# A change to a kernel

A Trainium2 kernel in raw Bass. Each change is traced through the code before it is run; then its result is given, and at the end why.

## The inputs

From the reference program:

~~~python
kernel_name = 'mk_perceiver_d1_seqx_r4_d71b80'
~~~

The reference program's inputs, by name, type and shape:

~~~text
x: float32 [1, 128, 256]
ctx_1024: float32 [1, 12544, 256]
L0_xattn_w_sim: float32 [768]
L0_xattn_b_sim: float32 [1]
L0_xattn_W_qv: float32 [1024, 256]
L0_xattn_b_qv: float32 [256]
L0_attn_Wq: float32 [256, 256]
L0_attn_bq: float32 [256]
L0_attn_Wk: float32 [256, 256]
L0_attn_bk: float32 [256]
L0_attn_Wv: float32 [256, 256]
L0_attn_bv: float32 [256]
L0_attn_Wo: float32 [256, 256]
L0_attn_bo: float32 [256]
L0_ffn_W_r: float32 [256, 256]
L0_ffn_W_k: float32 [256, 256]
L0_ffn_W_v: float32 [256, 256]
L0_ffn_mu_r: float32 [256]
L0_ffn_mu_k: float32 [256]
~~~

## The kernel

This version passes the check below. Parts that the changes do not touch are left out, as marked.

~~~python
from contextlib import ExitStack
import numpy as np
import concourse.bass as bass
from concourse import mybir
P = 128
F32 = mybir.dt.float32
F32R = mybir.dt.float32r
BF16 = mybir.dt.bfloat16
ALU = mybir.AluOpType
ACT = mybir.ActivationFunctionType
AX_X = mybir.AxisListType.X
L = 128
D = 256
DH = D // P
HEADS = 16
HEAD_D = D // HEADS
S = 12544
TILES = 4
CHUNK = TILES * P
FULL = S // CHUNK
LAST_TILES = (S - FULL * CHUNK) // P
CHUNKS = FULL + 1
ITEM = CHUNK * DH
PAIRS = FULL // 2
GROUPS = PAIRS + 1
EXPS = 2 + PAIRS
RING = 10
PAIR_BUFS = 4
TURNED_BUFS = 4
LATE = CHUNKS - 2
EPS = 1e-5
WARM_START, WARM_MAX, WARM_NORM_1, WARM_COPY, WARM_NORM_2, WARM_SHIFT = 9, 6, 2, 2, 8, 4
WARM_Q, WARM_HEADS = 2, 2
FAR_BELOW = 3.0e38
WB_QV = 0
WB_Q = 4 * DH
WB_K = WB_Q + DH
WB_V = WB_K + DH
WB_O = WB_V + DH
WB_FK = WB_O + DH
WB_FR = WB_FK + DH
WB_FV = WB_FR + DH
WB = WB_FV + DH
VC_W1, VC_W2, VC_W3, VC_MUR, VC_MUK = (DH * n for n in range(5))
BR_QV, BR_O, BR_Q, BR_K, BR_V, BR_SIM = (D * n for n in range(6))
BR = 5 * D + 1
C_MASK, C_COS, C_SIN, C_ALL = 0, P, P + D, P + 2 * D
def build(nc, x, keys_in, keys_last_in, rows_in, rows_last_in, weights_in, vec_in, bias_in, const_in, out):
    keys_full = keys_in.rearrange("(k p) n -> k p n", p=P)
    rows_full = rows_in.rearrange("(k p) n -> k p n", p=P)
    def tiles_of(k):
        return LAST_TILES if k == CHUNKS - 1 else TILES
    def width_of(k):
        return tiles_of(k) * P
    def is_native(k):
        return k % 4 == 0
    native_before = [sum(is_native(j) for j in range(k)) for k in range(CHUNKS + 1)]
    split_before = [k - native_before[k] for k in range(CHUNKS + 1)]
    KEY_SPLITS = split_before[CHUNKS]
    def group_of(k):
        return k // 2
    def exp_of(k):
        return k if k < 2 else 2 + (k - 2) // 2
    def exp_columns(e):
        first = e if e < 2 else 2 + 2 * (e - 2)
        last = first if e < 2 else min(first + 1, CHUNKS - 1)
        return first * CHUNK, last * CHUNK + width_of(last)
    with ExitStack() as stack:
        def sb(name, shape, dt=F32):
            return stack.enter_context(nc.sbuf_tensor(name, shape, dt))
        def ps(name, shape, dt=F32):
            return stack.enter_context(nc.psum_tensor(name, shape, dt))
        def sem(name):
            return stack.enter_context(nc.semaphore(name))
# ... lines 75 to 83 left out
        bias = sb("bias", [1, BR])
        x_sb = sb("x_sb", [P, D])
        raw = sb("raw", [P, RING, ITEM])
        pair = sb("pair", [P, PAIR_BUFS, 2, ITEM], F32R)
        neg_scores = sb("neg_scores", [P, S])
        turned_high = sb("turned_high", [P, TURNED_BUFS, CHUNK], F32R)
        turned_low = sb("turned_low", [P, TURNED_BUFS, CHUNK], F32R)
        neg_max = sb("neg_max", [P, GROUPS + 1])
        row_sum = sb("row_sum", [P, EXPS])
        low_part = sb("low_part", [P, D])
        acc = sb("acc", [P, D])
# ... lines 95 to 101 left out
        normed_t = sb("normed_t", [P, 2, DH, P])
# ... lines 103 to 107 left out
        sim_max = sb("sim_max", [P, 1])
# ... lines 109 to 112 left out
        hc_hat_t = sb("hc_hat_t", [P, DH, P])
        total_inv = sb("total_inv", [P, 1])
        hq = sb("hq", [P, D])
        hq_t = sb("hq_t", [P, DH, P])
        h_hq_t = sb("h_hq_t", [P, DH, P])
        x1 = sb("x1", [P, D])
        with_cos = sb("with_cos", [P, 2, D])
        with_sin = sb("with_sin", [P, 2, D])
        rotated = sb("rotated", [P, 2, D])
        v = sb("v", [P, D])
        q_rot_t = sb("q_rot_t", [P, DH, P])
        kv = sb("kv", [P, DH, P])
        heads_t = sb("heads_t", [P, DH, P])
        x2 = sb("x2", [P, D])
        shifted = sb("shifted", [P, DH, P + 1])
        step_t = sb("step_t", [P, DH, P])
        xk_t = sb("xk_t", [P, DH, P])
        xr_t = sb("xr_t", [P, DH, P])
        k_relu = sb("k_relu", [P, DH, P])
        k_act = sb("k_act", [P, DH, P])
        gate = sb("gate", [P, D])
        mixed_out = sb("mixed_out", [P, D])
        x3 = sb("x3", [P, D])
        scores_ps = ps("scores_ps", [P, 3, 2 * CHUNK])
        mixed_ps = ps("mixed_ps", [P, CHUNK])
        side_ps = ps("side_ps", [P, CHUNK])
        banks = [scores_ps[:, g, h * CHUNK:(h + 1) * CHUNK] for g in range(3) for h in range(2)]
        probs_turned_ps = banks[0:TURNED_BUFS]
        late_ps = banks[4][:, 0:D]
        batt_ps = banks[5]
        hw1_ps = side_ps[:, D:D + 1]
        hcq_ps = side_ps[:, 0:D]
        turn_ps = banks[0][:, 0:D].rearrange("p (a l) -> p a l", a=DH)
        tail_idle_ps = banks[1]
# ... lines 147 to 159 left out
        w_qv_loaded = sem("w_qv_loaded")
# ... lines 161 to 180 left out
        high_done = sem("high_done")
        pool_high_done = sem("pool_high_done")
        low_done = sem("low_done")
        pair_used = sem("pair_used")
        native_done = sem("native_done")
        max_done = sem("max_done")
        exp_done = sem("exp_done")
        probs_turned_done = sem("probs_turned_done")
        probs_high_done = sem("probs_high_done")
        probs_low_done = sem("probs_low_done")
# ... lines 191 to 193 left out
        hw1_done = sem("hw1_done")
        sim_max_done = sem("sim_max_done")
# ... lines 196 to 201 left out
        hc_hat_done = sem("hc_hat_done")
# ... lines 203 to 235 left out
        block = stack.enter_context(nc.Block())
        def slot(item):
            return item % RING
        def loads(item):
            return 16 * (item // RING + 1)
        def keys_part(buf, k, a):
            return buf[:, a * width_of(k):(a + 1) * width_of(k)]
        def rows_tile(buf, t):
            return buf[:, t * D:(t + 1) * D]
        @block.sync
        def _(sp):
            def wait_for_slot(item):
                before = item - RING
                if before < 0:
                    return
                if before >= CHUNKS:
                    sp.wait_ge(low_done, KEY_SPLITS + before - CHUNKS + 1)
                elif is_native(before):
                    sp.wait_ge(native_done, native_before[before] + 1)
                else:
                    sp.wait_ge(low_done, split_before[before] + 1)
            sp.dma_start(x_sb[:, :], x).then_inc(x_loaded, 16)
            for k in range(CHUNKS):
                wait_for_slot(k)
                src = keys_full[k] if k < FULL else keys_last_in
                sp.dma_start(raw[:, slot(k), 0:width_of(k) * DH], src).then_inc(loaded[slot(k)], 16)
            blocks_in = weights_in.rearrange("p (b n) -> p b n", b=WB)
            for k in range(CHUNKS):
                item = CHUNKS + k
                wait_for_slot(item)
                src = rows_full[k] if k < FULL else rows_last_in
                sp.dma_start(raw[:, slot(item), 0:tiles_of(k) * D], src).then_inc(loaded[slot(item)], 16)
                if k == 5:
                    sp.dma_start(w[:, 0:WB_Q, :], blocks_in[:, 0:WB_Q, :]).then_inc(w_qv_loaded, 16)
                if k == 12:
                    sp.dma_start(w[:, WB_Q:WB, :], blocks_in[:, WB_Q:WB, :]).then_inc(w_loaded, 16)
                    sp.dma_start(const[:, :], const_in).then_inc(const_loaded, 16)
            sp.wait_ge(x3_done, DH)
            sp.dma_start(out, x3[:, :]).then_inc(out_stored, 16)
            sp.wait_ge(out_stored, 16)
        @block.gpsimd
        def _(pool):
            nc.gpsimd.memset(minus_half[:, :], -0.5).then_inc(minus_half_set, 1)
            nc.gpsimd.memset(ident[:, :], 0.0).then_inc(ident_zeroed, 1)
            pool.wait_ge(ident_zeroed, 1)
            nc.gpsimd.affine_select(out=ident[:, :], in_=ident[:, :], compare_op=ALU.not_equal, fill=1.0, base=0,
                                    pattern=[[-1, P]], channel_multiplier=1).then_inc(ident_done, 1)
            nc.gpsimd.memset(shifted[:, :, 0:1], 0.0).then_inc(shift_zeroed, 1)
            pool.wait_ge(minus_half_set, 1)
            def power(n):
                pool.wait_ge(var_done, n + 1)
                nc.gpsimd.tensor_tensor(out=ln_rstd[:, n:n + 1], in0=ln_var[:, n:n + 1], in1=minus_half[:, :],
                                        op=ALU.pow).then_inc(rstd_done, 1)
            power(0)
            for k in range(FULL):
                item, use = CHUNKS + k, KEY_SPLITS + k
                pool.wait_ge(loaded[slot(item)], loads(item))
                pool.wait_ge(pair_used, use - PAIR_BUFS + 1)
                nc.gpsimd.tensor_copy(out=pair[:, use % PAIR_BUFS, 0, 2 * D:4 * D], in_=raw[:, slot(item), 2 * D:4 * D])\
                    .then_inc(pool_high_done, 1)
            power(1)
            power(2)
        @block.scalar
        def _(act):
            act.wait_ge(minus_half_set, 1)
            nc.scalar.activation(warm[:, :], minus_half[:, :], ACT.Exp)
            act.dma_start(vec[:, :], vec_in).then_inc(vec_loaded, 16)
            act.dma_start(bias[:, :], bias_in).then_inc(bias_loaded, 16)
            def take_high(item, use, columns):
                act.wait_ge(loaded[slot(item)], loads(item))
                if use >= PAIR_BUFS:
                    act.wait_ge(pair_used, use - PAIR_BUFS + 1)
                nc.scalar.activation(pair[:, use % PAIR_BUFS, 0, 0:columns], raw[:, slot(item), 0:columns], ACT.Copy)\
                    .then_inc(high_done, 1)
            def keys_high(k):
                take_high(k, split_before[k], width_of(k) * DH)
            def rows_high(k):
                take_high(CHUNKS + k, KEY_SPLITS + k, 2 * D)
            def exps(e):
                first, last = exp_columns(e)
                nc.scalar.activation(neg_scores[:, first:last], neg_scores[:, first:last], ACT.Exp,
                                     bias=neg_max[:, GROUPS:GROUPS + 1], scale=-1.0,
                                     accum_out=row_sum[:, e:e + 1]).then_inc(exp_done, 1)
            def probs_high(k):
                act.wait_ge(probs_turned_done, k + 1)
                if k >= TURNED_BUFS:
                    act.wait_ge(pair_used, KEY_SPLITS + k - TURNED_BUFS + 1)
                nc.scalar.activation(turned_high[:, k % TURNED_BUFS, 0:width_of(k)],
                                     probs_turned_ps[k % TURNED_BUFS][:, 0:width_of(k)], ACT.Copy)\
                    .then_inc(probs_high_done, 1)
            keys_high(1)
            act.wait_ge(q_done, 1)
            nc.scalar.activation(q_high[:, :, :], q_t[:, :, :], ACT.Copy).then_inc(q_high_done, 1)
            nc.scalar.activation(normed_t[:, 0, :, :], side_ps[:, 0:D].rearrange("p (a l) -> p a l", a=DH),
                                 ACT.Copy).then_inc(normed_t_done, 1)
            for k in range(2, CHUNKS):
                if not is_native(k):
                    keys_high(k)
            rows_high(0)
            rows_high(1)
            act.wait_ge(max_done, GROUPS + 1)
            exps(0)
            exps(1)
            probs_high(0)
            exps(2)
            probs_high(1)
            rows_high(2)
            rows_high(3)
            for k in range(2, CHUNKS):
                if k % 2 == 0 and k + 2 < CHUNKS:
                    exps(exp_of(k + 2))
                probs_high(k)
                if k == 4:
                    act.wait_ge(batt_max_done, 1)
                    nc.scalar.activation(batt[:, :], sim_max[:, :], ACT.Exp, bias=batt_neg_max[:, :])\
                        .then_inc(batt_done, 1)
                if k == 8:
                    act.wait_ge(hc_bar_scaled, 1)
                    for a in range(DH):
                        nc.scalar.activation(hc_hat_t[:, a, :], normed_t[:, 0, a, :], ACT.Identity,
                                             scale=hc_bar[:, a:a + 1]).then_inc(hc_hat_done, 1)
                if k + 2 < CHUNKS:
                    rows_high(k + 2)
            act.wait_ge(pair_used, KEY_SPLITS + LATE)
            act.wait_ge(total_inv_done, 1)
            nc.scalar.activation(low_part[:, :], mixed_ps[:, D:2 * D], ACT.Copy, scale=total_inv[:, :])\
                .then_inc(low_part_done, 1)
            nc.scalar.activation(sigmoid_warm[:, :], minus_half[:, :], ACT.Sigmoid)
            act.wait_ge(hq_turned, 1)
            nc.scalar.activation(hq_t[:, :, :], turn_ps, ACT.Copy).then_inc(hq_t_done, 1)
            act.wait_ge(normed_done, 2)
            nc.scalar.activation(x1[:, :], hcq_ps, ACT.Copy).then_inc(x1_done, 1)
            act.wait_ge(normed_turned, 2)
            nc.scalar.activation(normed_t[:, 1, :, :], turn_ps, ACT.Copy).then_inc(normed_t_done, 1)
            act.wait_ge(v_projected, 1)
            nc.scalar.activation(v[:, :], v_ps, ACT.Copy).then_inc(v_done, 1)
            act.wait_ge(q_rot_turned, 1)
            nc.scalar.activation(q_rot_t[:, :, :], turn_ps, ACT.Copy).then_inc(q_rot_t_done, 1)
            act.wait_ge(heads_done, 1)
            nc.scalar.activation(heads_t[:, :, :], heads_ps, ACT.Copy).then_inc(heads_copied, 1)
            act.wait_ge(normed_done, 3)
            nc.scalar.activation(x2[:, :], x2_ps, ACT.Copy).then_inc(x2_done, 1)
            act.wait_ge(shift_zeroed, 1)
            act.wait_ge(normed_turned, 3)
            for a in range(DH):
                nc.scalar.activation(shifted[:, a, 1:P + 1], turn_ps[:, a, :], ACT.Copy).then_inc(shifted_done, 1)
            for b in range(DH):
                act.wait_ge(k_projected, b + 1)
                nc.scalar.activation(k_relu[:, b, :], k_t_ps[b], ACT.Relu).then_inc(k_relu_done, 1)
            act.wait_ge(r_projected, 1)
            nc.scalar.activation(gate[:, :], r_ps, ACT.Sigmoid).then_inc(gate_done, 1)
        @block.vector
        def _(dve):
            def layer_norm(n, source):
                nc.vector.bn_stats(ln_six[:, n, :], source).then_inc(stats_done, 1)
                dve.wait_ge(stats_done, n + 1)
                nc.vector.bn_aggr(ln_mv[:, n, :], ln_six[:, n, :]).then_inc(mv_done, 1)
                dve.wait_ge(mv_done, n + 1)
                nc.vector.tensor_scalar_add(ln_var[:, n:n + 1], ln_mv[:, n, 1:2], EPS).then_inc(var_done, 1)
                dve.wait_ge(rstd_done, n + 1)
                nc.vector.tensor_scalar(normed[:, n, :], source, ln_mv[:, n, 0:1], ln_rstd[:, n:n + 1],
                                        ALU.subtract, ALU.mult).then_inc(normed_done, 1)
            def take_low(item, use, columns):
                dve.wait_ge(high_done, use + 1)
                nc.vector.tensor_tensor(out=pair[:, use % PAIR_BUFS, 1, 0:columns], in0=raw[:, slot(item), 0:columns],
                                        in1=pair[:, use % PAIR_BUFS, 0, 0:columns].bitcast(F32), op=ALU.subtract)\
                    .then_inc(low_done, 1)
            def keys_low(k):
                take_low(k, split_before[k], width_of(k) * DH)
            def rows_low(k):
                if k < FULL:
                    dve.wait_ge(pool_high_done, k + 1)
                take_low(CHUNKS + k, KEY_SPLITS + k, tiles_of(k) * D)
            def running_max(g):
                last = min(2 * g + 1, CHUNKS - 1)
                first_col, last_col = 2 * g * CHUNK, last * CHUNK + width_of(last)
                if is_native(last):
                    dve.wait_ge(native_done, native_before[last + 1])
                else:
                    dve.wait_ge(pair_used, split_before[last + 1])
                dve.wait_ge(max_done, g + 1)
                nc.vector.tensor_scalar(neg_scores[:, first_col:last_col], scores_ps[:, g % 3, 0:last_col - first_col],
                                        -1.0, neg_max[:, g:g + 1], ALU.mult, ALU.min,
                                        accum_out=neg_max[:, g + 1:g + 2]).then_inc(max_done, 1)
            def probs_low(k):
                dve.wait_ge(probs_high_done, k + 1)
                nc.vector.tensor_tensor(out=turned_low[:, k % TURNED_BUFS, 0:width_of(k)],
                                        in0=probs_turned_ps[k % TURNED_BUFS][:, 0:width_of(k)],
                                        in1=turned_high[:, k % TURNED_BUFS, 0:width_of(k)].bitcast(F32),
                                        op=ALU.subtract).then_inc(probs_low_done, 1)
            nc.vector.memset(idle[:, :], 0.0).then_inc(idle_zeroed, 1)
            nc.vector.memset(neg_max[:, 0:1], FAR_BELOW).then_inc(max_done, 1)
            nc.vector.memset(ones[:, :], 1.0).then_inc(ones_set, 1)
            dve.wait_ge(x_loaded, 16)
# ... lines 430 to 438 left out
            nc.vector.tensor_tensor(out=q_low[:, :, :], in0=q_t[:, :, :], in1=q_high[:, :, :].bitcast(F32),
                                    op=ALU.subtract).then_inc(q_low_done, 1)
            keys_low(1)
            for g in range(GROUPS):
                for k in (2 * g + 2, 2 * g + 3):
                    if k < CHUNKS and not is_native(k):
                        keys_low(k)
                running_max(g)
            dve.wait_ge(hw1_done, 1)
            dve.wait_ge(max_done, GROUPS + 1)
            nc.vector.tensor_tensor(out=sim_max[:, :], in0=hw1_ps, in1=neg_max[:, GROUPS:GROUPS + 1],
                                    op=ALU.subtract).then_inc(sim_max_done, 1)
            rows_low(0)
            rows_low(1)
            probs_low(0)
            probs_low(1)
            rows_low(2)
            rows_low(3)
            for k in range(2, CHUNKS):
                if k == 3:
                    dve.wait_ge(sim_max_spread, 1)
                    nc.vector.tensor_reduce(batt_neg_max[:, :], batt_ps[:, 0:P], axis=AX_X, op=ALU.max,
                                            negate=True).then_inc(batt_max_done, 1)
                if k == 7:
                    dve.wait_ge(hc_bar_done, 1)
# ... lines 464 to 467 left out
                if k == CHUNKS - 2:
                    dve.wait_ge(exp_done, EXPS)
                    nc.vector.tensor_reduce(total[:, :], row_sum[:, :], axis=AX_X, op=ALU.add).then_inc(total_done, 1)
                    dve.wait_ge(total_done, 1)
                    nc.vector.reciprocal(total_inv[:, :], total[:, :]).then_inc(total_inv_done, 1)
                probs_low(k)
                if k + 2 < CHUNKS:
                    rows_low(k + 2)
            dve.wait_ge(total_inv_done, 1)
            dve.wait_ge(low_part_done, 1)
            nc.vector.scalar_tensor_tensor(acc[:, :], mixed_ps[:, 0:D], total_inv[:, :], low_part[:, :],
                                           ALU.mult, ALU.add).then_inc(acc_done, 1)
            dve.wait_ge(acc_done, 1)
            dve.wait_ge(pair_used, KEY_SPLITS + CHUNKS)
            nc.vector.scalar_tensor_tensor(hq[:, :], late_ps, total_inv[:, :], acc[:, :],
                                           ALU.mult, ALU.add).then_inc(hq_done, 1)
            dve.wait_ge(hq_t_done, 1)
            nc.vector.tensor_tensor(out=h_hq_t[:, :, :], in0=normed_t[:, 0, :, :], in1=hq_t[:, :, :],
                                    op=ALU.mult).then_inc(h_hq_done, 1)
            dve.wait_ge(hcq_done, 1)
            layer_norm(1, hcq_ps)
# ... lines 489 to 510 left out
            for mixed_t, col, done in ((xk_t, VC_MUK, xk_done), (xr_t, VC_MUR, xr_done)):
                for a in range(DH):
                    dve.wait_ge(step_done, a + 1)
                    nc.vector.scalar_tensor_tensor(mixed_t[:, a, :], step_t[:, a, :], vec[:, col + a:col + a + 1],
                                                   shifted[:, a, 0:P], ALU.mult, ALU.add).then_inc(done, 1)
            for b in range(DH):
                dve.wait_ge(k_relu_done, b + 1)
# ... lines 518 to 520 left out
            for c in range(DH):
                dve.wait_ge(mix_done, c + 1)
                nc.vector.tensor_tensor(out=mixed_out[:, c * P:(c + 1) * P], in0=mix_ps[c],
                                        in1=gate[:, c * P:(c + 1) * P], op=ALU.mult).then_inc(mixed_out_done, 1)
            dve.wait_ge(x2_done, 1)
            for c in range(DH):
# ... lines 527 to 530 left out
        def _(pe):
            def keep_warm(n, where):
                for _ in range(n):
                    nc.tensor.matmul(where, idle[:, 0:P], idle[:, :], start=True, stop=True)
            def turn_square(source):
                for a in range(DH):
                    last = nc.tensor.transpose(turn_ps[:, a, :], source[:, a * P:(a + 1) * P], ident[:, :])
                return last
            def add_bias(out_ps, col, start=True):
                nc.tensor.matmul(out_ps, ones[0:1, :], bias[0:1, col:col + D], start=start, stop=False)
            def scores(k):
                width = width_of(k)
                at = (k % 2) * CHUNK
                out_ps = scores_ps[:, group_of(k) % 3, at:at + width]
                if group_of(k) >= 3 and k % 2 == 0:
                    pe.wait_ge(max_done, group_of(k) - 3 + 2)
                if is_native(k):
                    pe.wait_ge(loaded[slot(k)], loads(k))
                    for a in range(DH):
                        last = nc.tensor.matmul(out_ps, q_t[:, a, :], keys_part(raw[:, slot(k), :], k, a),
                                                start=(a == 0), stop=(a == DH - 1))
                    last.then_inc(native_done, 1)
                    return
                use = split_before[k]
                high, low = pair[:, use % PAIR_BUFS, 0, :], pair[:, use % PAIR_BUFS, 1, :]
                pe.wait_ge(high_done, use + 1)
                for a in range(DH):
                    nc.tensor.matmul(out_ps, q_high[:, a, :], keys_part(high, k, a), start=(a == 0), stop=False)
                for a in range(DH):
                    nc.tensor.matmul(out_ps, q_low[:, a, :], keys_part(high, k, a), start=False, stop=False)
                pe.wait_ge(low_done, use + 1)
                for a in range(DH):
                    last = nc.tensor.matmul(out_ps, q_high[:, a, :], keys_part(low, k, a), start=False,
                                            stop=(a == DH - 1))
                last.then_inc(pair_used, 1)
            def turn_probs(k):
                pe.wait_ge(exp_done, exp_of(k) + 1)
                if k >= TURNED_BUFS:
                    pe.wait_ge(probs_low_done, k - TURNED_BUFS + 1)
                for t in range(tiles_of(k)):
                    col = k * CHUNK + t * P
                    last = nc.tensor.transpose(probs_turned_ps[k % TURNED_BUFS][:, t * P:(t + 1) * P],
                                               neg_scores[:, col:col + P], ident[:, :])
                last.then_inc(probs_turned_done, 1)
            def mix(k):
                use = KEY_SPLITS + k
                both = pair[:, use % PAIR_BUFS, :, :]
                high = pair[:, use % PAIR_BUFS, 0, :]
                low = pair[:, use % PAIR_BUFS, 1, :]
                pe.wait_ge(low_done, use + 1)
                pe.wait_ge(probs_low_done, k + 1)
                for t in range(tiles_of(k)):
                    probs_high = turned_high[:, k % TURNED_BUFS, t * P:(t + 1) * P]
                    probs_low = turned_low[:, k % TURNED_BUFS, t * P:(t + 1) * P]
                    end = t == tiles_of(k) - 1
                    if k < LATE:
                        nc.tensor.matmul(mixed_ps[:, :].rearrange("p (h d) -> p h d", h=2), probs_high,
                                         both[:, :, t * D:(t + 1) * D], start=(k == 0 and t == 0), stop=False)
                        last = nc.tensor.matmul(mixed_ps[:, 0:D], probs_low, rows_tile(high, t), start=False,
                                                stop=(k == LATE - 1 and end))
                    else:
                        nc.tensor.matmul(late_ps, probs_high, rows_tile(high, t), start=(k == LATE and t == 0),
                                         stop=False)
                        nc.tensor.matmul(late_ps, probs_high, rows_tile(low, t), start=False, stop=False)
                        last = nc.tensor.matmul(late_ps, probs_low, rows_tile(high, t), start=False,
                                                stop=(k == CHUNKS - 1 and end))
                last.then_inc(pair_used, 1)
            def features(kind, source, halves=range(DH), start=False, stop=False):
                for a in halves:
                    last = nc.tensor.matmul(hcq_ps, source[:, a, :], w[:, WB_QV + kind * DH + a, :],
                                            start=start and a == 0, stop=stop and a == DH - 1)
                return last
# ... lines 603 to 616 left out
            pe.wait_ge(vec_loaded, 16)
            pe.wait_ge(bias_loaded, 16)
            pe.wait_ge(normed_t_done, 1)
            for a in range(DH):
                nc.tensor.matmul(hw1_ps, normed_t[:, 0, a, :], vec[:, VC_W1 + a:VC_W1 + a + 1],
                                 start=(a == 0), stop=False)
            nc.tensor.matmul(hw1_ps, ones[0:1, :], bias[0:1, BR_SIM:BR_SIM + 1],
                             start=False, stop=True).then_inc(hw1_done, 1)
            keep_warm(WARM_MAX, mixed_ps[:, :])
            turn_probs(0)
            turn_probs(1)
            mix(0)
            turn_probs(2)
            turn_probs(3)
            mix(1)
            for k in range(2, CHUNKS):
                if k + 2 < CHUNKS:
                    turn_probs(k + 2)
                if k == 2:
                    pe.wait_ge(sim_max_done, 1)
                    nc.tensor.matmul(batt_ps[:, 0:P], sim_max[:, 0:1].to_broadcast([P, P]), ident[:, :],
                                     start=True, stop=True).then_inc(sim_max_spread, 1)
                if k == 6:
                    pe.wait_ge(batt_done, 1)
# ... lines 641 to 643 left out
                    nc.tensor.matmul(batt_ps[:, DH:DH + 1], ones[:, :], batt[:, :], start=True, stop=True)\
                        .then_inc(hc_bar_done, 1)
                if k == 10:
                    pe.wait_ge(w_qv_loaded, 16)
                    features(0, normed_t[:, 0, :, :], start=True)
                    add_bias(hcq_ps, BR_QV, start=False)
                    nc.tensor.matmul(hcq_ps, ident[:, :], x_sb[:, :], start=False, stop=False)
                    pe.wait_ge(hc_hat_done, DH)
                    features(3, hc_hat_t)
                mix(k)
            pe.wait_ge(hq_done, 1)
            turn_square(hq).then_inc(hq_turned, 1)
            pe.wait_ge(hq_t_done, 1)
            features(1, hq_t)
            pe.wait_ge(h_hq_done, 1)
            features(2, h_hq_t, stop=True).then_inc(hcq_done, 1)
            for out_ps, col in ((q_ps, BR_Q), (k_ps, BR_K), (v_ps, BR_V), (x2_ps, BR_O)):
                add_bias(out_ps, col)
# ... lines 662 to 716 left out
def constants():
    c = np.zeros((P, C_ALL), np.float32)
    head = np.arange(P) // HEAD_D
    c[:, C_MASK:C_MASK + P] = (head[:, None] == head[None, :]) * np.float32(HEAD_D ** -0.5)
    power = np.arange(0, HEAD_D, 2).astype(np.float64)
    freqs = np.where(power < 10, 10000.0 ** -power, 0.0).astype(np.float32)
    angles = np.arange(L, dtype=np.float32)[:, None] * freqs[None, :]
    cos, sin = np.cos(angles), np.sin(angles)
    c[:, C_COS:C_COS + D] = np.tile(np.repeat(cos, 2, axis=1), (1, HEADS))
    c[:, C_SIN:C_SIN + D] = np.tile(np.stack([-sin, sin], axis=-1).reshape(L, HEAD_D), (1, HEADS))
    return c
def kernel(**inputs):
# ... lines 729 to 731 left out
    def blocks(m):
        return [m[i:i + P] for i in range(0, m.shape[0], P)]
# ... lines 734 to 738 left out
    at = FULL * CHUNK
# ... lines 740 to 753 left out
    args = [nc.dram_tensor(name, value.shape, F32, kind="ExternalInput").ap() for name, value in arrays.items()]
    out = nc.dram_tensor("out_dram", (L, D), F32, kind="ExternalOutput").ap()
# ... lines 756 to 759 left out
~~~

## The check

Each version is built for the chip and then run in the instruction-level simulator with its race detector on. The run must end, and the outputs must be finite and agree with the reference within bounds. A version can fail by a data race, a semaphore race, a deadlock, NaN or inf, wrong values, a read of memory that it has not written, or a refusal by the build. The simulator fills memory that was never written with NaN and refuses most reads of bytes that still belong to an earlier tile.

## Change 1, to the kernel above

~~~diff
--- before.py
+++ after.py
@@ -22,14 +22,12 @@
 CHUNKS = FULL + 1
 ITEM = CHUNK * DH
 PAIRS = FULL // 2
-GROUPS = PAIRS + 1
-EXPS = 2 + PAIRS
-RING = 10
-PAIR_BUFS = 4
+RING = 8
+PAIR_BUFS = 6
 TURNED_BUFS = 4
 LATE = CHUNKS - 2
 EPS = 1e-5
-WARM_START, WARM_MAX, WARM_NORM_1, WARM_COPY, WARM_NORM_2, WARM_SHIFT = 9, 6, 2, 2, 8, 4
+WARM_START, WARM_NORM_1, WARM_COPY, WARM_NORM_2, WARM_SHIFT = 9, 2, 2, 8, 4
 WARM_Q, WARM_HEADS = 2, 2
 FAR_BELOW = 3.0e38
 WB_QV = 0
@@ -53,18 +51,27 @@
     def width_of(k):
         return tiles_of(k) * P
     def is_native(k):
-        return k % 4 == 0
+        return k % 8 == 0
     native_before = [sum(is_native(j) for j in range(k)) for k in range(CHUNKS + 1)]
     split_before = [k - native_before[k] for k in range(CHUNKS + 1)]
+    split_chunks = [k for k in range(CHUNKS) if not is_native(k)]
     KEY_SPLITS = split_before[CHUNKS]
-    def group_of(k):
-        return k // 2
-    def exp_of(k):
-        return k if k < 2 else 2 + (k - 2) // 2
-    def exp_columns(e):
-        first = e if e < 2 else 2 + 2 * (e - 2)
-        last = first if e < 2 else min(first + 1, CHUNKS - 1)
-        return first * CHUNK, last * CHUNK + width_of(last)
+    USES = KEY_SPLITS + CHUNKS
+    pool_low_uses = [split_before[k] for k in range(CHUNKS) if k % 4 == 3] + [KEY_SPLITS, KEY_SPLITS + 1]
+    pool_lows_before = [sum(u < use for u in pool_low_uses) for use in range(USES + 1)]
+    dve_lows_before = [use - pool_lows_before[use] for use in range(USES + 1)]
+    WHOLE_HIGHS = 3
+    evictions = [(k, k + 1) for k in range(0, CHUNKS - 3, 2)] + [(k,) for k in range(CHUNKS - 3, CHUNKS)]
+    EVICTIONS = len(evictions)
+    eviction_of = {k: e for e, chunks in enumerate(evictions) for k in chunks}
+    exp_columns = [(0, CHUNK // 2), (CHUNK // 2, CHUNK), (CHUNK, 2 * CHUNK)] \
+        + [(k * CHUNK, min((k + 2) * CHUNK, S)) for k in range(2, CHUNKS, 2)]
+    EXPS = len(exp_columns)
+    parts = [(0, 0, 2), (0, 2, 4)] + [(k, 0, tiles_of(k)) for k in range(1, CHUNKS)]
+    part_exp = [0, 1, 2] + [3 + (k - 2) // 2 for k in range(2, CHUNKS)]
+    parts_through = [sum(k <= j for k, _, _ in parts) for j in range(CHUNKS)]
+    def parts_of(k):
+        return [p for p, part in enumerate(parts) if part[0] == k]
     with ExitStack() as stack:
         def sb(name, shape, dt=F32):
             return stack.enter_context(nc.sbuf_tensor(name, shape, dt))
@@ -88,7 +95,7 @@
         neg_scores = sb("neg_scores", [P, S])
         turned_high = sb("turned_high", [P, TURNED_BUFS, CHUNK], F32R)
         turned_low = sb("turned_low", [P, TURNED_BUFS, CHUNK], F32R)
-        neg_max = sb("neg_max", [P, GROUPS + 1])
+        neg_max = sb("neg_max", [P, EVICTIONS + 1])
         row_sum = sb("row_sum", [P, EXPS])
         low_part = sb("low_part", [P, D])
         acc = sb("acc", [P, D])
@@ -116,8 +123,10 @@
         hq_t = sb("hq_t", [P, DH, P])
         h_hq_t = sb("h_hq_t", [P, DH, P])
         x1 = sb("x1", [P, D])
-        with_cos = sb("with_cos", [P, 2, D])
-        with_sin = sb("with_sin", [P, 2, D])
+        def over_scores(at, a, n):
+            return neg_scores[:, at:at + a * n].rearrange("p (a n) -> p a n", a=a)
+        with_cos = over_scores(0, 2, D)
+        with_sin = over_scores(2 * D, 2, D)
         rotated = sb("rotated", [P, 2, D])
         v = sb("v", [P, D])
         q_rot_t = sb("q_rot_t", [P, DH, P])
@@ -125,11 +134,11 @@
         heads_t = sb("heads_t", [P, DH, P])
         x2 = sb("x2", [P, D])
         shifted = sb("shifted", [P, DH, P + 1])
-        step_t = sb("step_t", [P, DH, P])
-        xk_t = sb("xk_t", [P, DH, P])
-        xr_t = sb("xr_t", [P, DH, P])
-        k_relu = sb("k_relu", [P, DH, P])
-        k_act = sb("k_act", [P, DH, P])
+        step_t = over_scores(4 * D, DH, P)
+        xk_t = over_scores(5 * D, DH, P)
+        xr_t = over_scores(6 * D, DH, P)
+        k_relu = over_scores(7 * D, DH, P)
+        k_act = over_scores(8 * D, DH, P)
         gate = sb("gate", [P, D])
         mixed_out = sb("mixed_out", [P, D])
         x3 = sb("x3", [P, D])
@@ -140,7 +149,7 @@
         probs_turned_ps = banks[0:TURNED_BUFS]
         late_ps = banks[4][:, 0:D]
         batt_ps = banks[5]
-        hw1_ps = side_ps[:, D:D + 1]
+        hw1_ps = banks[3][:, 0:1]
         hcq_ps = side_ps[:, 0:D]
         turn_ps = banks[0][:, 0:D].rearrange("p (a l) -> p a l", a=DH)
         tail_idle_ps = banks[1]
@@ -181,6 +190,7 @@
         high_done = sem("high_done")
         pool_high_done = sem("pool_high_done")
         low_done = sem("low_done")
+        pool_low_done = sem("pool_low_done")
         pair_used = sem("pair_used")
         native_done = sem("native_done")
         max_done = sem("max_done")
@@ -242,6 +252,11 @@
             return buf[:, a * width_of(k):(a + 1) * width_of(k)]
         def rows_tile(buf, t):
             return buf[:, t * D:(t + 1) * D]
+        def wait_for_low(engine, use):
+            if use in pool_low_uses:
+                engine.wait_ge(pool_low_done, pool_lows_before[use] + 1)
+            else:
+                engine.wait_ge(low_done, dve_lows_before[use] + 1)
         @block.sync
         def _(sp):
             def wait_for_slot(item):
@@ -249,11 +264,11 @@
                 if before < 0:
                     return
                 if before >= CHUNKS:
-                    sp.wait_ge(low_done, KEY_SPLITS + before - CHUNKS + 1)
+                    wait_for_low(sp, KEY_SPLITS + before - CHUNKS)
                 elif is_native(before):
                     sp.wait_ge(native_done, native_before[before] + 1)
                 else:
-                    sp.wait_ge(low_done, split_before[before] + 1)
+                    wait_for_low(sp, split_before[before])
             sp.dma_start(x_sb[:, :], x).then_inc(x_loaded, 16)
             for k in range(CHUNKS):
                 wait_for_slot(k)
@@ -265,7 +280,7 @@
                 wait_for_slot(item)
                 src = rows_full[k] if k < FULL else rows_last_in
                 sp.dma_start(raw[:, slot(item), 0:tiles_of(k) * D], src).then_inc(loaded[slot(item)], 16)
-                if k == 5:
+                if k == 1:
                     sp.dma_start(w[:, 0:WB_Q, :], blocks_in[:, 0:WB_Q, :]).then_inc(w_qv_loaded, 16)
                 if k == 12:
                     sp.dma_start(w[:, WB_Q:WB, :], blocks_in[:, WB_Q:WB, :]).then_inc(w_loaded, 16)
@@ -287,7 +302,13 @@
                 nc.gpsimd.tensor_tensor(out=ln_rstd[:, n:n + 1], in0=ln_var[:, n:n + 1], in1=minus_half[:, :],
                                         op=ALU.pow).then_inc(rstd_done, 1)
             power(0)
-            for k in range(FULL):
+            for use in pool_low_uses:
+                item = CHUNKS + use - KEY_SPLITS if use >= KEY_SPLITS else split_chunks[use]
+                pool.wait_ge(high_done, use + 1)
+                nc.gpsimd.tensor_tensor(out=pair[:, use % PAIR_BUFS, 1, :], in0=raw[:, slot(item), :],
+                                        in1=pair[:, use % PAIR_BUFS, 0, :].bitcast(F32), op=ALU.subtract)\
+                    .then_inc(pool_low_done, 1)
+            for k in range(WHOLE_HIGHS, FULL):
                 item, use = CHUNKS + k, KEY_SPLITS + k
                 pool.wait_ge(loaded[slot(item)], loads(item))
                 pool.wait_ge(pair_used, use - PAIR_BUFS + 1)
@@ -310,18 +331,19 @@
             def keys_high(k):
                 take_high(k, split_before[k], width_of(k) * DH)
             def rows_high(k):
-                take_high(CHUNKS + k, KEY_SPLITS + k, 2 * D)
+                take_high(CHUNKS + k, KEY_SPLITS + k, ITEM if k < WHOLE_HIGHS else 2 * D)
             def exps(e):
-                first, last = exp_columns(e)
+                first, last = exp_columns[e]
                 nc.scalar.activation(neg_scores[:, first:last], neg_scores[:, first:last], ACT.Exp,
-                                     bias=neg_max[:, GROUPS:GROUPS + 1], scale=-1.0,
+                                     bias=neg_max[:, EVICTIONS:EVICTIONS + 1], scale=-1.0,
                                      accum_out=row_sum[:, e:e + 1]).then_inc(exp_done, 1)
-            def probs_high(k):
-                act.wait_ge(probs_turned_done, k + 1)
+            def probs_high(p):
+                k, first, last = parts[p]
+                act.wait_ge(probs_turned_done, p + 1)
                 if k >= TURNED_BUFS:
                     act.wait_ge(pair_used, KEY_SPLITS + k - TURNED_BUFS + 1)
-                nc.scalar.activation(turned_high[:, k % TURNED_BUFS, 0:width_of(k)],
-                                     probs_turned_ps[k % TURNED_BUFS][:, 0:width_of(k)], ACT.Copy)\
+                nc.scalar.activation(turned_high[:, k % TURNED_BUFS, first * P:last * P],
+                                     probs_turned_ps[k % TURNED_BUFS][:, first * P:last * P], ACT.Copy)\
                     .then_inc(probs_high_done, 1)
             keys_high(1)
             act.wait_ge(q_done, 1)
@@ -331,20 +353,21 @@
             for k in range(2, CHUNKS):
                 if not is_native(k):
                     keys_high(k)
-            rows_high(0)
-            rows_high(1)
-            act.wait_ge(max_done, GROUPS + 1)
+            for k in range(WHOLE_HIGHS):
+                rows_high(k)
+            act.wait_ge(max_done, EVICTIONS + 1)
             exps(0)
             exps(1)
             probs_high(0)
             exps(2)
             probs_high(1)
-            rows_high(2)
+            exps(3)
+            probs_high(2)
             rows_high(3)
             for k in range(2, CHUNKS):
                 if k % 2 == 0 and k + 2 < CHUNKS:
-                    exps(exp_of(k + 2))
-                probs_high(k)
+                    exps(part_exp[k + 3])
+                probs_high(k + 1)
                 if k == 4:
                     act.wait_ge(batt_max_done, 1)
                     nc.scalar.activation(batt[:, :], sim_max[:, :], ACT.Exp, bias=batt_neg_max[:, :])\
@@ -403,25 +426,28 @@
             def keys_low(k):
                 take_low(k, split_before[k], width_of(k) * DH)
             def rows_low(k):
-                if k < FULL:
-                    dve.wait_ge(pool_high_done, k + 1)
+                if WHOLE_HIGHS <= k < FULL:
+                    dve.wait_ge(pool_high_done, k - WHOLE_HIGHS + 1)
                 take_low(CHUNKS + k, KEY_SPLITS + k, tiles_of(k) * D)
-            def running_max(g):
-                last = min(2 * g + 1, CHUNKS - 1)
-                first_col, last_col = 2 * g * CHUNK, last * CHUNK + width_of(last)
+            def running_max(e):
+                first, last = evictions[e][0], evictions[e][-1]
+                first_col, last_col = first * CHUNK, last * CHUNK + width_of(last)
+                scores_at = first % 2 * CHUNK
                 if is_native(last):
                     dve.wait_ge(native_done, native_before[last + 1])
                 else:
                     dve.wait_ge(pair_used, split_before[last + 1])
-                dve.wait_ge(max_done, g + 1)
-                nc.vector.tensor_scalar(neg_scores[:, first_col:last_col], scores_ps[:, g % 3, 0:last_col - first_col],
-                                        -1.0, neg_max[:, g:g + 1], ALU.mult, ALU.min,
-                                        accum_out=neg_max[:, g + 1:g + 2]).then_inc(max_done, 1)
-            def probs_low(k):
-                dve.wait_ge(probs_high_done, k + 1)
-                nc.vector.tensor_tensor(out=turned_low[:, k % TURNED_BUFS, 0:width_of(k)],
-                                        in0=probs_turned_ps[k % TURNED_BUFS][:, 0:width_of(k)],
-                                        in1=turned_high[:, k % TURNED_BUFS, 0:width_of(k)].bitcast(F32),
+                dve.wait_ge(max_done, e + 1)
+                nc.vector.tensor_scalar(neg_scores[:, first_col:last_col],
+                                        scores_ps[:, first // 2 % 3, scores_at:scores_at + last_col - first_col],
+                                        -1.0, neg_max[:, e:e + 1], ALU.mult, ALU.min,
+                                        accum_out=neg_max[:, e + 1:e + 2]).then_inc(max_done, 1)
+            def probs_low(p):
+                k, first, last = parts[p]
+                dve.wait_ge(probs_high_done, p + 1)
+                nc.vector.tensor_tensor(out=turned_low[:, k % TURNED_BUFS, first * P:last * P],
+                                        in0=probs_turned_ps[k % TURNED_BUFS][:, first * P:last * P],
+                                        in1=turned_high[:, k % TURNED_BUFS, first * P:last * P].bitcast(F32),
                                         op=ALU.subtract).then_inc(probs_low_done, 1)
             nc.vector.memset(idle[:, :], 0.0).then_inc(idle_zeroed, 1)
             nc.vector.memset(neg_max[:, 0:1], FAR_BELOW).then_inc(max_done, 1)
@@ -439,20 +465,19 @@
             nc.vector.tensor_tensor(out=q_low[:, :, :], in0=q_t[:, :, :], in1=q_high[:, :, :].bitcast(F32),
                                     op=ALU.subtract).then_inc(q_low_done, 1)
             keys_low(1)
-            for g in range(GROUPS):
-                for k in (2 * g + 2, 2 * g + 3):
-                    if k < CHUNKS and not is_native(k):
-                        keys_low(k)
-                running_max(g)
-            dve.wait_ge(hw1_done, 1)
-            dve.wait_ge(max_done, GROUPS + 1)
-            nc.vector.tensor_tensor(out=sim_max[:, :], in0=hw1_ps, in1=neg_max[:, GROUPS:GROUPS + 1],
-                                    op=ALU.subtract).then_inc(sim_max_done, 1)
-            rows_low(0)
-            rows_low(1)
+            for e, chunks in enumerate(evictions):
+                for k in chunks:
+                    if k + 2 < CHUNKS and not is_native(k + 2) and split_before[k + 2] not in pool_low_uses:
+                        keys_low(k + 2)
+                running_max(e)
+            rows_low(2)
             probs_low(0)
             probs_low(1)
-            rows_low(2)
+            dve.wait_ge(hw1_done, 1)
+            dve.wait_ge(max_done, EVICTIONS + 1)
+            nc.vector.tensor_tensor(out=sim_max[:, :], in0=hw1_ps, in1=neg_max[:, EVICTIONS:EVICTIONS + 1],
+                                    op=ALU.subtract).then_inc(sim_max_done, 1)
+            probs_low(2)
             rows_low(3)
             for k in range(2, CHUNKS):
                 if k == 3:
@@ -470,7 +495,7 @@
                     nc.vector.tensor_reduce(total[:, :], row_sum[:, :], axis=AX_X, op=ALU.add).then_inc(total_done, 1)
                     dve.wait_ge(total_done, 1)
                     nc.vector.reciprocal(total_inv[:, :], total[:, :]).then_inc(total_inv_done, 1)
-                probs_low(k)
+                probs_low(k + 1)
                 if k + 2 < CHUNKS:
                     rows_low(k + 2)
             dve.wait_ge(total_inv_done, 1)
@@ -541,9 +566,9 @@
             def scores(k):
                 width = width_of(k)
                 at = (k % 2) * CHUNK
-                out_ps = scores_ps[:, group_of(k) % 3, at:at + width]
-                if group_of(k) >= 3 and k % 2 == 0:
-                    pe.wait_ge(max_done, group_of(k) - 3 + 2)
+                out_ps = scores_ps[:, k // 2 % 3, at:at + width]
+                if k >= 6:
+                    pe.wait_ge(max_done, eviction_of[k - 6] + 2)
                 if is_native(k):
                     pe.wait_ge(loaded[slot(k)], loads(k))
                     for a in range(DH):
@@ -558,16 +583,17 @@
                     nc.tensor.matmul(out_ps, q_high[:, a, :], keys_part(high, k, a), start=(a == 0), stop=False)
                 for a in range(DH):
                     nc.tensor.matmul(out_ps, q_low[:, a, :], keys_part(high, k, a), start=False, stop=False)
-                pe.wait_ge(low_done, use + 1)
+                wait_for_low(pe, use)
                 for a in range(DH):
                     last = nc.tensor.matmul(out_ps, q_high[:, a, :], keys_part(low, k, a), start=False,
                                             stop=(a == DH - 1))
                 last.then_inc(pair_used, 1)
-            def turn_probs(k):
-                pe.wait_ge(exp_done, exp_of(k) + 1)
+            def turn_probs(p):
+                k, first, last_tile = parts[p]
+                pe.wait_ge(exp_done, part_exp[p] + 1)
                 if k >= TURNED_BUFS:
-                    pe.wait_ge(probs_low_done, k - TURNED_BUFS + 1)
-                for t in range(tiles_of(k)):
+                    pe.wait_ge(probs_low_done, parts_through[k - TURNED_BUFS])
+                for t in range(first, last_tile):
                     col = k * CHUNK + t * P
                     last = nc.tensor.transpose(probs_turned_ps[k % TURNED_BUFS][:, t * P:(t + 1) * P],
                                                neg_scores[:, col:col + P], ident[:, :])
@@ -577,9 +603,11 @@
                 both = pair[:, use % PAIR_BUFS, :, :]
                 high = pair[:, use % PAIR_BUFS, 0, :]
                 low = pair[:, use % PAIR_BUFS, 1, :]
-                pe.wait_ge(low_done, use + 1)
-                pe.wait_ge(probs_low_done, k + 1)
+                wait_for_low(pe, use)
+                part_ends = {parts[p][1]: p + 1 for p in parts_of(k)}
                 for t in range(tiles_of(k)):
+                    if t in part_ends:
+                        pe.wait_ge(probs_low_done, part_ends[t])
                     probs_high = turned_high[:, k % TURNED_BUFS, t * P:(t + 1) * P]
                     probs_low = turned_low[:, k % TURNED_BUFS, t * P:(t + 1) * P]
                     end = t == tiles_of(k) - 1
@@ -617,21 +645,26 @@
             pe.wait_ge(vec_loaded, 16)
             pe.wait_ge(bias_loaded, 16)
             pe.wait_ge(normed_t_done, 1)
+            pe.wait_ge(max_done, eviction_of[21] + 2)
             for a in range(DH):
                 nc.tensor.matmul(hw1_ps, normed_t[:, 0, a, :], vec[:, VC_W1 + a:VC_W1 + a + 1],
                                  start=(a == 0), stop=False)
             nc.tensor.matmul(hw1_ps, ones[0:1, :], bias[0:1, BR_SIM:BR_SIM + 1],
                              start=False, stop=True).then_inc(hw1_done, 1)
-            keep_warm(WARM_MAX, mixed_ps[:, :])
+            add_bias(hcq_ps, BR_QV)
             turn_probs(0)
             turn_probs(1)
+            pe.wait_ge(w_qv_loaded, 16)
+            features(0, normed_t[:, 0, :, :])
+            turn_probs(2)
             mix(0)
-            turn_probs(2)
             turn_probs(3)
+            pe.wait_ge(sim_max_done, 1)
+            turn_probs(4)
             mix(1)
             for k in range(2, CHUNKS):
                 if k + 2 < CHUNKS:
-                    turn_probs(k + 2)
+                    turn_probs(k + 3)
                 if k == 2:
                     pe.wait_ge(sim_max_done, 1)
                     nc.tensor.matmul(batt_ps[:, 0:P], sim_max[:, 0:1].to_broadcast([P, P]), ident[:, :],
@@ -644,15 +677,13 @@
                     nc.tensor.matmul(batt_ps[:, DH:DH + 1], ones[:, :], batt[:, :], start=True, stop=True)\
                         .then_inc(hc_bar_done, 1)
                 if k == 10:
-                    pe.wait_ge(w_qv_loaded, 16)
-                    features(0, normed_t[:, 0, :, :], start=True)
-                    add_bias(hcq_ps, BR_QV, start=False)
                     nc.tensor.matmul(hcq_ps, ident[:, :], x_sb[:, :], start=False, stop=False)
-                    pe.wait_ge(hc_hat_done, DH)
-                    features(3, hc_hat_t)
                 mix(k)
+            pe.wait_ge(hc_hat_done, DH)
+            features(3, hc_hat_t, halves=[0])
             pe.wait_ge(hq_done, 1)
             turn_square(hq).then_inc(hq_turned, 1)
+            features(3, hc_hat_t, halves=[1])
             pe.wait_ge(hq_t_done, 1)
             features(1, hq_t)
             pe.wait_ge(h_hq_done, 1)
~~~

### Trace

1. Hunks in order.
- `RING` 8, `PAIR_BUFS` 6; `GROUPS`, `WARM_MAX` go.
- `is_native` becomes `k % 8 == 0`; new tables `pool_low_uses`, `pool_lows_before`, `dve_lows_before`, `evictions`, `exp_columns`, `parts`.
- `neg_max` gets `EVICTIONS + 1` columns.
- `with_cos`, `with_sin`, `step_t`, `xk_t`, `xr_t`, `k_relu`, `k_act` become views of `neg_scores`.
- `hw1_ps` moves from `side_ps` to `banks[3]`.
- New semaphore `pool_low_done`, new helper `wait_for_low`.
- Sync: slot waits use the helper; the `w_qv_loaded` DMA moves to k == 1.
- Pool: subtracts for some low halves; high copies start at `WHOLE_HIGHS`.
- ScalarE: whole-item `rows_high` for k < 3; `exps` and `probs_high` per part.
- VectorE: `rows_low`, `running_max`, `probs_low` reindexed; some lows skipped; `sim_max` moved. `take_low` is not in the diff.
- TensorE: new waits in `scores`, `turn_probs`, `mix`; `hw1_ps` and `hcq_ps` groups reordered.

2. Constants. S = 12544 and CHUNK = 512 give FULL = 24, LAST_TILES = 2, CHUNKS = 25. Natives are 0, 8, 16, 24, so KEY_SPLITS = 21 and USES = 46. `split_before`: k=1→0, 2→1, 3→2, 4→3, 5→4, 6→5, 7→6, 9→7, 10→8, 11→9, 15→13, 19→16, 23→20. `pool_low_uses` = [2, 6, 9, 13, 16, 20, 21, 22]. `evictions` holds 11 pairs (0,1)…(20,21), then (22,), (23,), (24,): EVICTIONS = 14. EXPS = 3 + 12 = 15, `parts` has 26 entries.

3. Space. `raw` loses 2 × 4 KiB, `pair` gains 2 × 8 KiB, and the seven views free 2+2+1+1+1+1+1 = 9 KiB. Net −1 KiB per partition. The views reach column 9·D = 2304 of 12544.

4. Do the low counts match the waits? `take_low` still increments `low_done` once per VectorE call, and now waits go through `dve_lows_before[use] + 1`. VectorE order: `keys_low(1)` (use 0), then k+2 = 2 (use 1), 3 skipped, 4 (use 3), 5 (use 4), 6 (use 5), 7 skipped, 8 native, 9 (use 7). For use 7, `pool_lows_before` = 2, so the wait is `low_done >= 6`, and use 7 is the sixth call (0, 1, 3, 4, 5, 7). Rows: VectorE runs `rows_low(2)` (use 23), `rows_low(3)`, then 4…24. Key calls number 21 − 6 = 15, and use 23 gives 23 − 8 + 1 = 16. Pool uses are ascending, so `pool_lows_before[use] + 1` matches. Counts agree.

5. ScalarE sequence after the maximum. The diff turns `rows_high(0); rows_high(1)` into `for k in range(WHOLE_HIGHS)` (0, 1, 2), then keeps `rows_high(3)`, and the loop gives `rows_high(k + 2)` for k = 2…22, that is 4…24. `high_done` therefore still counts uses in order, and `dve.wait_ge(high_done, use + 1)` holds.

6. Pool low operands: `raw`, `pair` are SBUF. Output `pair[..., 1, :]` is F32R, written by `tensor_tensor` on GpSimd; whether the builder allows that dtype for this instruction, the Trainium skill does not say. All pool items are full width (k = 3…23, rows 0, 1), and `rows_high(0..1)` now writes all ITEM columns first. The write into slot `use % 6` follows `high_done >= use + 1`, whose producer waited `pair_used >= use − 5`. Ordered.

7. Ring progress at the turn. `rows_high(0)`: item 25, `before` = 17, use 14, low on VectorE at e = 7. Needs `pair_used >= 16`. `rows_high(2)`: item 27, `before` 19 (pool use 16), `pair_used >= 18` (scores of k = 20). None depend on ScalarE work issued later. Pool high copy k = 3: item 28, `pair_used >= 19`; follows pool lows 21, 22, which need `rows_high(1)`. `rows_high(3)` waits the same. Item 33 (k = 8) waits use 21 on `pool_low_done`; ScalarE's read of that slot precedes it through `high_done`. No cycle.

8. Score banks. Chunk k uses bank 2·(k//2 % 3) + k%2. `scores(k)` waits `max_done >= eviction_of[k−6] + 2`; the memset gives 1, eviction e gives e + 2. k = 24 (bank 0) waits eviction 9 = (18,19). Chunk 22 is bank 4, 23 bank 5 (`scores_at` 512), 24 bank 0. `running_max(0)` waits `pair_used >= split_before[2] = 1`; chunk 0's matmuls were earlier, and the Trainium skill (PSUM — Partial Sum Buffer) states that matmuls complete in program order. The calls of `scores` are left out (partly left out: kernel).

9. `hw1_ps` in bank 3. Last scores there: chunk 21; `pe.wait_ge(max_done, eviction_of[21] + 2)` = 12 covers eviction 10. Bank 3 is next written by `turn_probs(4)` (k = 3), after `pe.wait_ge(sim_max_done, 1)`. VectorE reaches `sim_max` after `probs_low(0)`, `probs_low(1)`, which need only `turn_probs(0..1)`. Closed.

10. Split chunk 0: do two engines meet in bank 0? Part 0 = (0, 0, 2) covers columns 0:256 of `probs_turned_ps[0]`, part 1 = (0, 2, 4) columns 256:512 of the same bank, all 128 partitions.
- `turn_probs(0)` waits `exp_done >= 1`, writes 0:256, `probs_turned_done` = 1.
- `turn_probs(1)` waits only `exp_done >= part_exp[1] + 1 = 2`; k = 0 < 4 skips the `probs_low_done` wait. It writes bank 0, columns 256:512.
- ScalarE: `exps(0)`, `exps(1)`, `probs_high(0)`, which waits `probs_turned_done >= 1` and reads bank 0, columns 0:256.
Both `probs_high(0)` and `turn_probs(1)` are released at about the end of `exps(1)`. `probs_high(0)` waits for part 0 only, and TensorE waits on nothing from `probs_high(0)`. No semaphore orders them. The Trainium skill (PSUM — Partial Sum Buffer) states that a TensorE write and a ScalarE read on one bank × quadrant collide even at disjoint columns, and that guards go by bank. In the passing code each chunk's bank was fully written before `probs_high` read it.

11. Further on the same bank. `probs_low(0)` waits `probs_high_done >= 1` and reads bank 0, 0:256, unordered with `turn_probs(1)`. `probs_high(1)` waits `probs_turned_done >= 2` and reads 256:512, with no wait on `probs_low_done`: a ScalarE read beside a VectorE read in one bank, which that page also counts as a collision. Three unordered pairs exist.

12. `hcq_ps`. `add_bias(hcq_ps, BR_QV)` now opens the group with `start=True`; `hw1_ps` has left that bank, so no other start clears its bits. It overwrites `side_ps[:, 0:D]`, whose ScalarE reader signals `normed_t_done`, waited above. `features(0)` follows `w_qv_loaded`; the DMA at k == 1 needs only item 26's slot. `features(3)` halves use defaults, no start. `keep_warm` removed carried no waits; `mix(0)` still starts `mixed_ps`.

13. Remaining indices. `part_exp[k + 3]` for k = 2 is `part_exp[5]` = 4, last k = 22 is `part_exp[25]` = 14; `exps(3)` is explicit. `parts_through[j]` = j + 2, so `turn_probs` for k = 4 waits both parts of chunk 0. `mix(0)` waits 1 at t = 0, 2 at t = 2. The tail views are written after `hq_done`, which follows every transpose; some of their writers are left out.

14. Weighing. No count mismatch or cycle appeared. The unordered accesses to bank 0 in steps 10 and 11 are present on every schedule and come right after the first exponentials, before anything in the tail. They touch disjoint bytes, so a detector working only by address would let the version pass; the stated failure includes bank conflicts. A build refusal of the pool subtract is a lesser possibility. The forecast is a data race on PSUM bank 0.

Verdict before the run: it fails with a data race (chance of passing: 30 in 100).

### Result

The version failed with a data race.

~~~text
PsumBankConflict: PSUM bank conflict (core 0): Activation READ(scores_ps) and the earlier PE WRITE(scores_ps) both use PSUM bank 0, partitions 0-31, and nothing orders them: the earlier instruction is PE instruction #153 and engine Activation is only synchronized with PE instructions through #151.
Prior Instruction I-1029 :  PE Matmult out=[dt.float32@scores_ps_set+384:[[3072, 128], [1, 128]]] in=[dt.float32@ident_set:[[128, 128], [1, 128]], dt.float32@neg_scores_set+384:[[12544, 128], [1, 128]]] start_tensor_calc=True stop_tensor_calc=True is_transpose=True tile_size=(128, 128) tile_position=(0, 0)  update:S[probs_turned_done]++1
Current Instruction I-325 : ACT Activation wait:S[probs_turned_done]>=1 out=[dt.float32r@turned_high_set:[[2048, 128], [1, 256]]] in=[dt.float32@scores_ps_set:[[3072, 128], [1, 256]], 0, 1, 0] func=ActivationFunctionType.Copy  update:S[probs_high_done]++1
~~~

## Trying a fix

Step 10 found it: the message pairs `probs_high(0)`, waiting `probs_turned_done` >= 1, with the last transpose of `turn_probs(1)`, PE #153 at column 384; ordering reaches #151. Moving part 1 to idle bank 5 also separates step 11's pairs and keeps the split.

~~~diff
--- before.py
+++ after.py
@@ -150,4 +150,5 @@
         late_ps = banks[4][:, 0:D]
         batt_ps = banks[5]
+        bank_of_turned_part = [banks[5 if p == 1 else part[0] % TURNED_BUFS] for p, part in enumerate(parts)]
         hw1_ps = banks[3][:, 0:1]
         hcq_ps = side_ps[:, 0:D]
@@ -344,5 +345,5 @@
                     act.wait_ge(pair_used, KEY_SPLITS + k - TURNED_BUFS + 1)
                 nc.scalar.activation(turned_high[:, k % TURNED_BUFS, first * P:last * P],
-                                     probs_turned_ps[k % TURNED_BUFS][:, first * P:last * P], ACT.Copy)\
+                                     bank_of_turned_part[p][:, first * P:last * P], ACT.Copy)\
                     .then_inc(probs_high_done, 1)
             keys_high(1)
@@ -447,5 +448,5 @@
                 dve.wait_ge(probs_high_done, p + 1)
                 nc.vector.tensor_tensor(out=turned_low[:, k % TURNED_BUFS, first * P:last * P],
-                                        in0=probs_turned_ps[k % TURNED_BUFS][:, first * P:last * P],
+                                        in0=bank_of_turned_part[p][:, first * P:last * P],
                                         in1=turned_high[:, k % TURNED_BUFS, first * P:last * P].bitcast(F32),
                                         op=ALU.subtract).then_inc(probs_low_done, 1)
@@ -596,5 +597,5 @@
                 for t in range(first, last_tile):
                     col = k * CHUNK + t * P
-                    last = nc.tensor.transpose(probs_turned_ps[k % TURNED_BUFS][:, t * P:(t + 1) * P],
+                    last = nc.tensor.transpose(bank_of_turned_part[p][:, t * P:(t + 1) * P],
                                                neg_scores[:, col:col + P], ident[:, :])
                 last.then_inc(probs_turned_done, 1)
~~~

Parts 0 and 1 now use banks 0 and 5, so their accesses share no bank. Bank 5's last scores, chunk 23, are evicted before `exps(0)`. `mix(0)` waits `probs_low_done` >= 2 before the `batt_ps` matmul at k == 2 overwrites bank 5. `turn_probs(5)` waits for both parts before reusing bank 0. No semaphore count or space total changes. The remaining risk is a second fault in the tail views or left-out lines; passing is likelier than not. Chance of passing: 77 in 100.

The patched version passed the check.

The pass confirms that moving part 1 to bank 5 cures the fault: parts 0 and 1 no longer share a bank, and no wait was added (the patched version was not run on a chip). The split and its overlap are kept. Bank 5 is in use until `mix(0)` has waited for both parts, before the `batt_ps` matmul at k == 2. A wait for both parts in `probs_high(0)` would order only the two pairs with TensorE's writes, at the cost of that overlap; `probs_high(1)` and `probs_low(0)` would still need an order between them, since both read bank 0.

## Why change 1 failed

The rule comes from the message and from the Trainium skill (PSUM — Partial Sum Buffer): two engines on one bank × quadrant must be ordered, even at disjoint columns. In the original kernel a chunk's single increment followed all its transposes, so ScalarE read a finished bank.

By that page, an overlap on a chip raises `PSUM_COLLISION` and mostly gives the reader wrong data (not run).

The trace in hindsight. Step 10 decided it and holds: it named the pair that the message reports.

The runs settle two doubts. The detector works by bank and quadrant, not only by address (step 14). Step 14 is wrong that the stated failure includes bank conflicts: the check names only a data race, and it is the message that shows a bank conflict counted as one. The build accepts the GpSimd subtract into F32R (step 6). The pairs of step 11 were not reported, and the patched version does not have them.

Step 8 (calls of `scores`) and step 13 (writers of the tail views) rested partly on left-out lines, and so did step 12 for any other earlier users of `side_ps`; the patched version keeps that code and the simulator accepted it.

To carry over. When a change splits a PSUM tile into parts that are signalled separately, work out the bank of each part and check that no two engines access parts in the same bank × quadrant, reads and writes alike, without a semaphore that orders them.
